# A change to a kernel

A Trainium2 kernel in Tile for eight cores. Each change is traced through the code before it is run; then its result is given, and at the end why.

## The inputs

From the reference program:

~~~python
kernel_name = 'mk_seq_postln_d1_jaxref_r8_73e5c8'
~~~

The reference program's inputs, by name, type and shape, before any split over the cores:

~~~text
L0_attn_x: bfloat16 [2, 1024, 256]
L0_attn_w_dkv: bfloat16 [256, 64]
L0_attn_w_kr: bfloat16 [256, 64]
L0_attn_w_uk: bfloat16 [64, 2048]
L0_attn_w_uv: bfloat16 [64, 2048]
L0_attn_w_dq: bfloat16 [256, 192]
L0_attn_w_qr: bfloat16 [192, 1024]
L0_attn_w_uq: bfloat16 [192, 2048]
L0_attn_w_o: bfloat16 [2048, 256]
L0_ffn_w1: bfloat16 [682, 256]
L0_ffn_w3: bfloat16 [682, 256]
L0_ffn_w2: bfloat16 [256, 682]
~~~

## The kernel

This version passes the check below. Lines that stand in the diff are not repeated here, as marked.

~~~python
# ... lines 1 to 4 stand in the diff
BF = mybir.dt.bfloat16
HF = mybir.dt.float16
F32 = mybir.dt.float32
ACT = mybir.ActivationFunctionType
ALU = mybir.AluOpType
# ... lines 10 to 71 stand in the diff
            for b in range(2):
# ... lines 73 to 153 stand in the diff
            sl = slice(j * 128, (j + 1) * 128)
            nc.tensor.matmul(ab[:, 0, 0:256], wqr[:, sl], cq[:, 0, :], start=True, stop=False)
# ... lines 156 to 276 stand in the diff
            nc.vector.bn_stats(st[:], src)
            nc.vector.bn_aggr(mv[:], st[:])
            ve = wp.tile([128, 1], F32, name="ve")
            nc.vector.tensor_scalar(out=ve[:], in0=mv[:, 1:2], scalar1=EPS, scalar2=None, op0=ALU.add)
# ... lines 281 to 325 stand in the diff
~~~

## The check

Each version is built for the chip and then run in the instruction-level simulator with its race detector on. The run must end, and the outputs must be finite and agree with the reference within bounds. A version can fail by a data race, a semaphore race, a deadlock, NaN or inf, wrong values, a read of memory that it has not written, or a refusal by the build. The simulator fills memory that was never written with NaN and refuses most reads of bytes that still belong to an earlier tile. Tile gives a tile its slot at its first write; tiles of one tag take their slots in the order in which the code first writes them, while other ready work may be reordered; a deadlock over slots is found when the kernel is built. The race detector takes semaphore waits and drains, with what follows from them, as order. Queue order serves between TensorE's matmuls and transposes, except in the row-tile case below; on another engine it does not order a compute instruction's write after an earlier compute instruction's read, whatever the distance. It also counts as data races, when nothing orders them, two engines on one PSUM bank and 32-partition quadrant, reads included; two matmuls from different row tiles of one tiling mode into one bank and quadrant; and two Pool instructions in which different Q7 cores both read or both write the same 16 partitions, the cores being counted from each operand's start partition. A wait on an engine's compute instruction covers its earlier compute instructions. Most reads of SBUF or PSUM bytes last written under another tensor's name are refused, padding included.

## Change 1, to the kernel above

~~~diff
--- before.py
+++ after.py
@@ -1,4 +1,6 @@
 import numpy as np
+import ml_dtypes
+from contextlib import ExitStack
 import concourse.bass as bass
 import concourse.tile as tile
 from concourse import mybir
@@ -10,62 +12,128 @@
 AX = mybir.AxisListType
 S = 1024
 D = 256
-H = 16
 TOK = 256
 HID = 682
-SHIFT = 58.0
+HS = 86
+SHIFT = 60.0
 SCALE = float(1.0 / np.sqrt(np.float32(192.0)))
 EPS = 1e-5
+ALL8 = ("core_a", "core_b", "hbm")
 def input_shard_spec():
-    return {"L0_attn_x": ("core_a", None, None)}
+    return {
+        "L0_attn_x": ("core_a", None, None),
+        "L0_attn_w_uq": (None, ALL8),
+        "L0_attn_w_uk": (None, ALL8),
+        "L0_attn_w_uv": (None, ALL8),
+        "L0_attn_w_o": (ALL8, None),
+        "L0_ffn_w2": (ALL8, None),
+    }
 def _tables():
     inv = 1.0 / 10000.0 ** (np.arange(0, 64, 2, dtype=np.float32) / 64.0)
     ang = np.arange(S, dtype=np.float32)[:, None] * inv[None, :].astype(np.float32)
-    c, s = np.cos(ang).T, np.sin(ang).T
-    cc = np.repeat(c, 2, axis=0)
-    ss = np.repeat(s, 2, axis=0)
+    cc = np.repeat(np.cos(ang).T, 2, axis=0)
+    ss = np.repeat(np.sin(ang).T, 2, axis=0)
     ss[0::2] *= -1.0
-    t = np.stack([np.concatenate([cc, cc]), np.concatenate([ss, ss])], axis=1)
-    return np.ascontiguousarray(t).astype(np.float32)
+    full = np.stack([np.concatenate([cc, cc]), np.concatenate([ss, ss])], axis=1)
+    keys = np.concatenate([full[0:64, :, 0:512], full[64:128, :, 512:1024]], axis=0)
+    return np.ascontiguousarray(full).astype(np.float16), np.ascontiguousarray(keys).astype(np.float16)
 def kernel(tc: tile.TileContext, ins: dict, outs: list) -> None:
     nc = tc.nc
     x = ins["L0_attn_x"]
     g = lambda n: ins["L0_attn_" + n]
     f = lambda n: ins["L0_ffn_" + n]
     out = outs[0]
-    pid = nc.sync.partition_id()
-    off = (pid % 4) * TOK
-    table = nc.inline_tensor(_tables().astype(np.float16), name="rope_tab")
-    eye = nc.inline_tensor(np.eye(128, dtype=np.float16), name="eye_tab")
-    from contextlib import ExitStack
+    groups = [list(range(8))]
+    full_np, keys_np = _tables()
+    table = nc.inline_tensor(full_np, name="rope_tab")
+    ktable = nc.inline_tensor(keys_np, name="rope_keys")
+    eye_h = nc.inline_tensor(np.eye(128, dtype=np.float16), name="eye_h")
+    eye_b = nc.inline_tensor(np.eye(128, dtype=ml_dtypes.bfloat16), name="eye_b")
+    mk = np.ones((8, 128), np.float32)
+    mk[7, 0:6] = 0.0
+    mask_t = nc.inline_tensor(mk, name="mask_t")
     with ExitStack() as es:
         cp = es.enter_context(tc.sbuf_pool(name="const", bufs=1))
         wp = es.enter_context(tc.sbuf_pool(name="work", bufs=2))
-        ppool = es.enter_context(tc.sbuf_pool(name="pt", bufs=3))
+        ppool = es.enter_context(tc.sbuf_pool(name="pt", bufs=4))
         psS = es.enter_context(tc.psum_pool(name="psS", bufs=2))
         psA = es.enter_context(tc.psum_pool(name="psA", bufs=1))
         psB = es.enter_context(tc.psum_pool(name="psB", bufs=1))
-        def ld(shape, src, name, dt=BF, eng=None):
-            t = cp.tile(shape, dt, name=name)
-            (eng or nc.sync).dma_start(out=t[:], in_=src)
-            return t
-        xb = ld([128, 8, 256], x[0].rearrange("(t p) d -> p t d", p=128), "xb")
-        wk = cp.tile([128, 2, 128], BF, name="wk")
-        nc.scalar.dma_start(out=wk[:, :, 0:64], in_=g("w_kr").rearrange("(c p) n -> p c n", p=128))
-        nc.scalar.dma_start(out=wk[:, :, 64:128], in_=g("w_dkv").rearrange("(c p) n -> p c n", p=128))
+        xb = [cp.tile([128, 4, 256], BF, name=f"xb{i}") for i in range(2)]
+        eyeb = cp.tile([128, 128], BF, name="eyeb")
+        eyeh = cp.tile([128, 128], HF, name="eyeh")
+        wuqs = cp.tile([128, 2, 256], BF, name="wuqs")
+        wuks = cp.tile([64, 256], BF, name="wuks")
+        wk = cp.tile([128, 2, 192], BF, name="wk")
         wdq = cp.tile([128, 2, 256], BF, name="wdq")
-        nc.scalar.dma_start(out=wdq[:, :, 0:192], in_=g("w_dq").rearrange("(c p) n -> p c n", p=128))
-        nc.scalar.dma_start(out=wdq[:, :, 192:256], in_=g("w_dq")[:, 128:192].rearrange("(c p) n -> p c n", p=128))
-        eyeh = ld([128, 128], eye[:, :], "eyeh", HF, nc.scalar)
-        tab = ld([128, 2, S], table[:, :, :], "tab", HF, nc.scalar)
-        xo = ld([128, 2, 256], x[0, bass.ds(off, TOK), :].rearrange("(t p) d -> p t d", p=128), "xo")
-        tabo = ld([128, 2, TOK], table[:, :, bass.ds(off, TOK)], "tabo", HF)
-        wqr = ld([128, 1024], g("w_qr")[0:128, :], "wqr")
+        kt = cp.tile([128, 2, 512], HF, name="kt")
+        qt = cp.tile([128, 2, TOK], HF, name="qt")
+        wqr = cp.tile([128, 1024], BF, name="wqr")
         wqr2 = cp.tile([128, 1024], BF, name="wqr2")
         wqr2r = cp.tile([128, 1024], BF, name="wqr2r")
+        wqrs = cp.tile([128, 1024], BF, name="wqrs")
+        wuvs = cp.tile([64, 256], BF, name="wuvs")
+        wos = cp.tile([128, 2, 256], BF, name="wos")
+        w13 = cp.tile([HS, 2, 256], BF, name="w13")
+        w2s = cp.tile([32, 688], BF, name="w2s")
+        xo = cp.tile([128, 2, 256], BF, name="xo")
+        mask = cp.tile([128, 1], F32, name="mask")
+        nc.sync.dma_start(out=xb[0][:], in_=x[0, 0:512].rearrange("(t p) d -> p t d", p=128))
+        nc.sync.dma_start(out=xb[1][:], in_=x[0, 512:1024].rearrange("(t p) d -> p t d", p=128))
+        nc.scalar.dma_start(out=eyeb[:], in_=eye_b[:, :])
+        nc.scalar.dma_start(out=wuqs[:, 0, :], in_=g("w_uq")[0:128, :])
+        nc.scalar.dma_start(out=wuqs[0:64, 1, :], in_=g("w_uq")[128:192, :])
+        nc.scalar.dma_start(out=wuqs[64:128, 1, :], in_=g("w_uq")[128:192, :])
+        nc.scalar.dma_start(out=wuks[:], in_=g("w_uk")[:, :])
+        nc.sync.dma_start(out=wk[:, :, 0:64], in_=g("w_kr").rearrange("(c p) n -> p c n", p=128))
+        nc.sync.dma_start(out=wk[:, :, 64:128], in_=g("w_dkv").rearrange("(c p) n -> p c n", p=128))
+        nc.scalar.dma_start(out=wdq[:, :, 0:192], in_=g("w_dq").rearrange("(c p) n -> p c n", p=128))
+        nc.sync.dma_start(out=wqr[:], in_=g("w_qr")[0:128, :])
+        nc.sync.dma_start(out=kt[:], in_=ktable[:, :, :])
         nc.sync.dma_start(out=wqr2[0:64, :], in_=g("w_qr")[128:192, :])
         nc.sync.dma_start(out=wqr2r[64:128, :], in_=g("w_qr")[128:192, :])
-        wqrs = cp.tile([128, 1024], BF, name="wqrs")
+        pid = nc.sync.partition_id()
+        off = (pid % 4) * TOK
+        nc.sync.dma_start(out=qt[:], in_=table[:, :, bass.ds(off, TOK)])
+        nc.sync.dma_start(out=eyeh[:], in_=eye_h[:, :])
+        nc.sync.dma_start(out=wuvs[:], in_=g("w_uv")[:, :])
+        nc.sync.dma_start(out=wos[:], in_=g("w_o").rearrange("(h p) n -> p h n", p=128))
+        hoff = nc.s_assert_within(pid * HS - (pid // 7) * 6, 0, HID - HS,
+                                  skip_runtime_bounds_check_because="pid <= 7, and pid // 7 takes the last slice back to HID - HS")
+        nc.gpsimd.memset(w2s[:, 602:608], 0.0)
+        for i, n in enumerate(("w1", "w3")):
+            nc.sync.dma_start(out=w13[:, i, :], in_=f(n)[bass.ds(hoff, HS), :])
+        nc.sync.dma_start(out=w2s[:, 0:602], in_=f("w2")[:, 0:602])
+        nc.sync.dma_start(out=w2s[:, 608:688], in_=f("w2")[:, 602:682])
+        nc.sync.dma_start(out=mask[:], in_=mask_t[bass.ds(pid, 1), :].rearrange("a p -> p a"))
+        nc.sync.dma_start(out=xo[:], in_=x[0, bass.ds(off, TOK), :].rearrange("(t p) d -> p t d", p=128))
+        mhalf = cp.tile([128, 1], F32, name="mhalf")
+        nc.gpsimd.memset(mhalf[:], -0.5)
+        ones = cp.tile([128, 128], F32, name="ones")
+        nc.gpsimd.memset(ones[:], 1.0)
+        nshift = cp.tile([128, 1], F32, name="nshift")
+        nc.gpsimd.memset(nshift[:], -SHIFT)
+        pid_pe = nc.tensor.partition_id()
+        off_pe = (pid_pe % 4) * TOK
+        wqk_all = cp.tile([128, 8, 256], HF, name="wqk_all")
+        wvo_all = cp.tile([128, 8, 256], HF, name="wvo_all")
+        wqk_own = cp.tile([128, 256], HF, name="wqk_own")
+        tT = cp.tile([128, 640], BF, name="tT")
+        p = psA.tile([128, 640], BF, name="ps_a")
+        for h in range(2):
+            for r in range(2):
+                nc.tensor.transpose(p[:, (h * 2 + r) * 128:(h * 2 + r + 1) * 128], wuqs[:, r, h * 128:(h + 1) * 128], eyeb[:])
+            nc.tensor.transpose(p[:, 512 + h * 64:576 + h * 64], wuks[:, h * 128:(h + 1) * 128], eyeb[0:64, 0:64])
+        nc.vector.tensor_copy(tT[:], p[:])
+        p = psB.tile([128, 2, 128], F32, name="ps_l")
+        for r in range(2):
+            for h in range(2):
+                nc.tensor.matmul(p[:, r, (1 - h) * 64:(2 - h) * 64], tT[:, (h * 2 + r) * 128:(h * 2 + r + 1) * 128],
+                                 tT[:, 512 + h * 64:576 + h * 64], start=True, stop=True)
+        nc.vector.tensor_copy(wqk_own[:], p[:].rearrange("p r n -> p (r n)"))
+        with tc.collective(replica_groups=groups, shared_outs=[wqk_all[:]], sems=1) as cc:
+            inc = cc.remote_dma_broadcast_einops(wqk_all[:], wqk_own[:], remote_sem=cc.sems[0], repeat="R p f -> S p R f")
+            cc.wait_inc(cc.sems[0], inc, acquire=[wqk_all[:]])
         def swap(dst, src, eng):
             d = dst.rearrange("p (i two) -> p i two", two=2)
             v = src.rearrange("p (i two) -> p i two", two=2)
@@ -73,81 +141,56 @@
                 eng.tensor_copy(d[:, :, b], v[:, :, 1 - b])
         wks = cp.tile([128, 2, 64], BF, name="wks")
         for c in range(2):
-            swap(wks[:, c, :], wk[:, c, 0:64], nc.vector)
-        for hf in range(4):
-            sl = slice(hf * 256, hf * 256 + 256)
+            swap(wks[:, c, :], wk[:, c, 0:64], nc.gpsimd)
+        nc.gpsimd.tensor_copy(wk[:, :, 128:192], wk[:, :, 64:128])
+        nc.gpsimd.tensor_copy(wdq[:, :, 192:256], wdq[:, :, 128:192])
+        for hf in range(2):
+            sl = slice(hf * 512, hf * 512 + 512)
             swap(wqrs[:, sl], wqr[:, sl], nc.gpsimd)
             swap(wqr2[64:128, sl], wqr2r[64:128, sl], nc.gpsimd)
-        wuq = ld([128, 2048], g("w_uq")[0:128, :], "wuq")
-        wuq2 = cp.tile([128, 8, 128], BF, name="wuq2")
-        rem = g("w_uq")[128:192, :].rearrange("r (j two c) -> two r j c", two=2, c=128)
-        nc.sync.dma_start(out=wuq2[0:64], in_=rem[0])
-        nc.sync.dma_start(out=wuq2[64:128], in_=rem[1])
-        wuk = ld([64, 2048], g("w_uk")[:, :], "wuk")
-        wuv = ld([64, 2048], g("w_uv")[:, :], "wuv")
-        wo = ld([128, 16, 256], g("w_o").rearrange("(h p) n -> p h n", p=128), "wo")
-        wn = []
-        for n in ("w1", "w3"):
-            t = cp.tile([128, 6, 256], BF, name=n + "n")
-            nc.gpsimd.memset(t[:, 5, :], 0.0)
-            nc.sync.dma_start(out=t[:, 0:5, :], in_=f(n)[0:640, :].rearrange("(c p) n -> p c n", p=128))
-            nc.sync.dma_start(out=t[0:42, 5, :], in_=f(n)[640:682, :])
-            wn.append(t)
-        w2n = ld([128, 2, HID], f("w2").rearrange("(c p) n -> p c n", p=128), "w2n")
-        wn.append(w2n)
-        eyeb = cp.tile([128, 128], BF, name="eyeb")
-        nc.vector.tensor_copy(eyeb[:], eyeh[:])
-        nshift = cp.tile([128, 1], F32, name="nshift")
-        nc.vector.memset(nshift[:], -SHIFT)
-        mhalf = cp.tile([128, 2], F32, name="mhalf")
-        nc.gpsimd.memset(mhalf[:], -0.5)
         xT = cp.tile([128, 2, S], BF, name="xT")
-        xoT = cp.tile([128, 2, TOK], BF, name="xoT")
-        for c in range(2):
-            p = psS.tile([128, 1024], BF, name="ps_s")
-            for t in range(8):
-                nc.tensor.transpose(p[:, t * 128:(t + 1) * 128], xb[:, t, c * 128:(c + 1) * 128], eyeb[:])
-            (nc.vector.tensor_copy if c == 0 else nc.scalar.copy)(xT[:, c, :], p[:])
-        p = psA.tile([128, 2, 256], BF, name="ps_a")
-        for c in range(2):
-            for t in range(2):
-                nc.tensor.transpose(p[:, c, t * 128:(t + 1) * 128], xo[:, t, c * 128:(c + 1) * 128], eyeb[:])
-        nc.vector.tensor_copy(xoT[:], p[:])
-        kn = cp.tile([128, S], HF, name="kn")
-        kf = cp.tile([128, S], HF, name="kf")
         for n in range(2):
-            sl = slice(n * 512, (n + 1) * 512)
-            pk = psS.tile([128, 2, 512], F32, name="ps_s")
-            for c in range(2):
-                nc.tensor.matmul(pk[:, 0, :], wk[:, c, :], xT[:, c, sl], start=c == 0, stop=c == 1)
-            for c in range(2):
-                nc.tensor.matmul(pk[0:64, 1, :], wks[:, c, :], xT[:, c, sl], start=c == 0, stop=c == 1)
-            ta = wp.tile([64, 2, 512], HF, name="kta")
-            nc.vector.tensor_tensor(out=ta[:], in0=pk[0:64], in1=tab[0:64, :, sl], op=ALU.mult)
-            nc.vector.tensor_tensor(out=kn[0:64, sl], in0=ta[:, 0], in1=ta[:, 1], op=ALU.add)
-            nc.scalar.copy(kn[64:128, sl], pk[64:128, 0, :])
-            nc.vector.tensor_copy(kf[0:64, sl], kn[64:128, sl])
-            nc.vector.tensor_copy(kf[64:128, sl], kn[0:64, sl])
-        v1 = cp.tile([128, 8, 65], HF, name="v1")
-        nc.gpsimd.memset(v1[:, :, 64:65], 1.0)
-        pv = psB.tile([128, 8, 64], F32, name="ps_l")
-        for t in range(8):
-            for c in range(2):
-                nc.tensor.matmul(pv[:, t, :], xT[:, c, t * 128:(t + 1) * 128], wk[:, c, 64:128], start=c == 0, stop=c == 1)
-        nc.scalar.copy(v1[:, :, 0:64], pv[:])
+            p = psS.tile([128, 2, 512], BF, name="ps_s")
+            for c in range(2):
+                for t in range(4):
+                    nc.tensor.transpose(p[:, c, t * 128:(t + 1) * 128], xb[n][:, t, c * 128:(c + 1) * 128], eyeb[:])
+            nc.vector.tensor_copy(xT[:, 0, n * 512:(n + 1) * 512], p[:, 0, :])
+            nc.scalar.copy(xT[:, 1, n * 512:(n + 1) * 512], p[:, 1, :])
         cq = cp.tile([128, 2, TOK], HF, name="cq")
         pc = psA.tile([128, 2, 256], F32, name="ps_a")
         for m in range(2):
             for c in range(2):
-                nc.tensor.matmul(pc[:, m, :], wdq[:, c, m * 128:(m + 1) * 128], xoT[:, c, :], start=c == 0, stop=c == 1)
+                nc.tensor.matmul(pc[:, m, :], wdq[:, c, m * 128:(m + 1) * 128], xT[:, c, bass.ds(off_pe, TOK)], start=c == 0, stop=c == 1)
         nc.vector.tensor_copy(cq[:], pc[:])
-        wukT = cp.tile([128, 16, 64], BF, name="wukT")
-        p = psS.tile([128, 16, 64], BF, name="ps_s")
-        for h in range(16):
-            nc.tensor.transpose(p[:, h, :], wuk[:, h * 128:(h + 1) * 128], eyeb[0:64, 0:64])
-        nc.scalar.copy(wukT[:], p[:])
+        kn = cp.tile([128, S], HF, name="kn")
+        kf = cp.tile([128, S], HF, name="kf")
+        pk = psS.tile([128, 2, 512], F32, name="ps_s")
+        for i, wsrc in enumerate((wk, wks)):
+            for c in range(2):
+                for n in range(2):
+                    nc.tensor.matmul(pk[n * 64:n * 64 + 64, i, :], wsrc[:, c, 0:64], xT[:, c, n * 512:(n + 1) * 512], start=c == 0, stop=c == 1)
+        pl = psS.tile([128, 2, 512], F32, name="ps_s")
+        for n in range(2):
+            for c in range(2):
+                nc.tensor.matmul(pl[:, n, :], wk[:, c, 64:192], xT[:, c, n * 512:(n + 1) * 512], start=c == 0, stop=c == 1)
+        ta = wp.tile([128, 2, 512], HF, name="kta")
+        nc.vector.tensor_tensor(out=ta[:], in0=pk[:], in1=kt[:], op=ALU.mult)
+        nc.scalar.copy(kn[64:128, :], pl[64:128].rearrange("p n k -> p (n k)"))
+        nc.vector.tensor_tensor(out=kn[0:64, 0:512], in0=ta[0:64, 0], in1=ta[0:64, 1], op=ALU.add)
+        nc.vector.tensor_tensor(out=kf[64:128, 512:1024], in0=ta[64:128, 0], in1=ta[64:128, 1], op=ALU.add)
+        nc.vector.tensor_copy(kn[0:64, 512:1024], kf[64:128, 512:1024])
+        nc.vector.tensor_copy(kf[64:128, 0:512], kn[0:64, 0:512])
+        nc.scalar.copy(kf[0:64, :], pl[0:64].rearrange("p n k -> p (n k)"))
+        v1 = cp.tile([128, 8, 65], HF, name="v1")
+        nc.gpsimd.memset(v1[:, :, 64:65], 1.0)
+        def values():
+            pv = psB.tile([128, 8, 64], F32, name="ps_l")
+            for t in range(8):
+                for c in range(2):
+                    nc.tensor.matmul(pv[:, t, :], xT[:, c, t * 128:(t + 1) * 128], wk[:, c, 64:128], start=c == 0, stop=c == 1)
+            nc.vector.tensor_copy(v1[:, :, 0:64], pv[:])
         olat = cp.tile([128, 2, 16, 64], HF, name="olat")
-        lsum = cp.tile([128, 16, 2], F32, name="lsum")
+        lsum = cp.tile([128, 2, 16], F32, name="lsum")
         qs = {}
         def qprep(j):
             ab = psA.tile([128, 2, 512], F32, name="ps_a")
@@ -156,121 +199,101 @@
             nc.tensor.matmul(ab[:, 1, 0:256], wqrs[:, sl], cq[:, 0, :], start=True, stop=False)
             nc.tensor.matmul(ab[:, 0, 0:256], wqr2[0:64, sl], cq[0:64, 1, :], start=False, stop=True)
             nc.tensor.matmul(ab[:, 1, 0:256], wqr2[64:128, sl], cq[64:128, 1, :], start=False, stop=True)
-            for i in range(2):
-                hh = 2 * j + i
-                nc.tensor.matmul(ab[:, i, 256:512], wuq[:, hh * 128:(hh + 1) * 128], cq[:, 0, :], start=True, stop=False)
-            for i in range(2):
-                r = slice(i * 64, i * 64 + 64)
-                nc.tensor.matmul(ab[:, i, 256:512], wuq2[r, j, :], cq[r, 1, :], start=False, stop=True)
-            qn = wp.tile([128, 2, 256], HF, name="qn")
-            nc.vector.tensor_copy(qn[:], ab[:, :, 256:512])
-            ta = wp.tile([128, 2, 256], HF, name="qta")
-            nc.vector.tensor_tensor(out=ta[:], in0=ab[:, :, 0:256], in1=tabo[:], op=ALU.mult)
-            pl = psB.tile([128, 256], F32, name="ps_l")
-            nc.tensor.matmul(pl[64:128, :], wukT[:, 2 * j, :], qn[:, 0, :], start=True, stop=True)
-            nc.tensor.matmul(pl[0:64, :], wukT[:, 2 * j + 1, :], qn[:, 1, :], start=True, stop=True)
-            q = wp.tile([128, 2, 256], HF, name="q", bufs=3)
-            nc.gpsimd.tensor_tensor(out=q[0:64, 0, :], in0=ta[0:64, 0, :], in1=ta[0:64, 1, :], op=ALU.add)
-            nc.gpsimd.tensor_tensor(out=q[64:128, 1, :], in0=ta[64:128, 0, :], in1=ta[64:128, 1, :], op=ALU.add)
-            nc.vector.tensor_copy(q[64:128, 0, :], pl[64:128, :])
-            nc.vector.tensor_copy(q[0:64, 1, :], pl[0:64, :])
+            pq = psB.tile([128, 256], F32, name="ps_l")
+            nc.tensor.matmul(pq[:], wqk_all[:, j, 0:128], cq[:, 0, :], start=True, stop=False)
+            nc.tensor.matmul(pq[:], wqk_all[0:64, j, 128:256], cq[0:64, 1, :], start=False, stop=True)
+            tq = wp.tile([128, 2, 256], HF, name="qta")
+            nc.vector.tensor_tensor(out=tq[:], in0=ab[:, :, 0:256], in1=qt[:], op=ALU.mult)
+            q = cp.tile([128, 2, 256], HF, name=f"qh{j}")
+            nc.gpsimd.tensor_tensor(out=q[0:64, 0, :], in0=tq[0:64, 0, :], in1=tq[0:64, 1, :], op=ALU.add)
+            nc.gpsimd.tensor_tensor(out=q[64:128, 1, :], in0=tq[64:128, 0, :], in1=tq[64:128, 1, :], op=ALU.add)
+            nc.vector.tensor_copy(q[64:128, 0, :], pq[64:128, :])
+            nc.vector.tensor_copy(q[0:64, 1, :], pq[0:64, :])
             qs[j] = q
         pts = {}
-        def scores(h):
+        def scores(h, b):
             q = qs[h // 2]
             k = kn if h % 2 == 0 else kf
-            pt = ppool.tile([128, 8, 256], BF, name="ptile")
-            for half in range(2):
-                ps = psS.tile([128, 4, 256], F32, name="ps_s")
-                for i in range(4):
-                    kb = half * 4 + i
-                    nc.tensor.matmul(ps[:, i, :], k[:, kb * 128:(kb + 1) * 128], q[:, h % 2, :], start=True, stop=True)
-                nc.scalar.activation(pt[:, half * 4:half * 4 + 4, :], ps[:], ACT.Exp, bias=nshift[:], scale=SCALE)
+            pt = ppool.tile([128, 8, 128], BF, name="ptile")
+            ps = psS.tile([128, 8, 128], F32, name="ps_s")
+            for kb in range(8):
+                nc.tensor.matmul(ps[:, kb, :], k[:, kb * 128:(kb + 1) * 128], q[:, h % 2, b * 128:(b + 1) * 128], start=True, stop=True)
+            nc.scalar.activation(pt[:], ps[:], ACT.Exp, bias=nshift[:], scale=SCALE)
             pts[h] = pt
-        def pvmm(j):
-            po = psB.tile([128, 4, 65], F32, name="ps_o")
+        def pvmm(j, b):
+            po = psB.tile([128, 2, 65], F32, name="ps_o")
             for i in range(2):
                 pt = pts.pop(2 * j + i)
-                for qb in range(2):
-                    for kb in range(8):
-                        nc.tensor.matmul(po[:, i * 2 + qb, :], pt[:, kb, qb * 128:(qb + 1) * 128], v1[:, kb, :], start=kb == 0, stop=kb == 7)
-            ls = lsum[:, 2 * j:2 * j + 2, :]
-            nc.vector.tensor_copy(ls, po[:, :, 64].rearrange("p (i b) -> p i b", i=2))
-            rc = wp.tile([128, 4], F32, name="rc")
-            nc.vector.reciprocal(rc[:], po[:, :, 64])
-            nc.vector.tensor_tensor(
-                out=olat[:, :, 2 * j:2 * j + 2, :].rearrange("p b i l -> p i b l"),
-                in0=po[:, :, 0:64].rearrange("p (i b) l -> p i b l", i=2),
-                in1=rc[:].rearrange("p (i b) -> p i b", i=2).unsqueeze(3).to_broadcast([128, 2, 2, 64]),
-                op=ALU.mult)
-        qprep(0)
-        for j in range(8):
-            scores(2 * j)
-            if j + 1 < 8:
-                qprep(j + 1)
-            scores(2 * j + 1)
-            if j > 0:
-                pvmm(j - 1)
-        pvmm(7)
-        wuvT = cp.tile([128, 16, 64], BF, name="wuvT")
-        p = psS.tile([128, 16, 64], BF, name="ps_s")
-        for h in range(16):
-            nc.tensor.transpose(p[:, h, :], wuv[:, h * 128:(h + 1) * 128], eyeb[0:64, 0:64])
-        nc.vector.tensor_copy(wuvT[:], p[:])
-        wvo = cp.tile([128, 8, 256], HF, name="wvo")
-        for j in range(8):
-            p = psA.tile([128, 256], F32, name="ps_a")
+                for kb in range(8):
+                    nc.tensor.matmul(po[:, i, :], pt[:, kb, :], v1[:, kb, :], start=kb == 0, stop=kb == 7)
+            nc.vector.tensor_copy(lsum[:, b, 2 * j:2 * j + 2], po[:, :, 64])
+            rc = wp.tile([128, 2], F32, name="rc")
+            nc.vector.reciprocal(rc[:], lsum[:, b, 2 * j:2 * j + 2])
+            nc.vector.tensor_tensor(out=olat[:, b, 2 * j:2 * j + 2, :], in0=po[:, :, 0:64],
+                                    in1=rc[:].unsqueeze(2).to_broadcast([128, 2, 64]), op=ALU.mult)
+        sc = cp.tile([128, 8], F32, name="sc")
+        neg = cp.tile([128, 3], F32, name="neg")
+        part = cp.tile([128, 3], F32, name="part")
+        part_all = cp.tile([128, 8, 3], F32, name="part_all")
+        ffn_own = cp.tile([128, 536], BF, name="ffn_own")
+        ffn_all = cp.tile([128, 8, 536], BF, name="ffn_all")
+        w13T = cp.tile([128, 4, 688], BF, name="w13T")
+        def prep_wvo():
+            wuvT = cp.tile([128, 128], BF, name="wuvT")
+            p = psB.tile([128, 128], BF, name="ps_o")
+            for h in range(2):
+                nc.tensor.transpose(p[:, h * 64:h * 64 + 64], wuvs[:, h * 128:(h + 1) * 128], eyeb[0:64, 0:64])
+            nc.vector.tensor_copy(wuvT[:], p[:])
+            p = psB.tile([128, 256], F32, name="ps_o")
+            for h in range(2):
+                nc.tensor.matmul(p[h * 64:h * 64 + 64, :], wuvT[:, h * 64:h * 64 + 64], wos[:, h, :], start=True, stop=True)
+            wvo_own = cp.tile([128, 256], HF, name="wvo_own")
+            nc.vector.tensor_copy(wvo_own[:], p[:])
+            nc.gpsimd.memset(part[:], 0.0)
+            with nc.allow_low_precision(reason="fp32 sums"):
+                for i in range(2):
+                    nc.vector.tensor_reduce(part[0:HS, i:i + 1], w13[:, i, :], axis=AX.X, op=ALU.add, apply_absolute_value=True)
+                nc.vector.tensor_reduce(part[0:32, 2:3], w2s[:], axis=AX.X, op=ALU.add, apply_absolute_value=True)
+            nc.vector.tensor_scalar(out=part[:, 0:2], in0=part[:, 0:2], scalar1=mask[:, 0:1], scalar2=None, op0=ALU.mult)
+            with tc.collective(replica_groups=groups, shared_outs=[wvo_all[:], part_all[:]], sems=1) as cc:
+                inc = cc.remote_dma_broadcast_einops(wvo_all[:], wvo_own[:], remote_sem=cc.sems[0], repeat="R p f -> S p R f")
+                inc += cc.remote_dma_broadcast_einops(part_all[:], part[:], remote_sem=cc.sems[0], repeat="R p f -> S p R f")
+                cc.wait_inc(cc.sems[0], inc, acquire=[wvo_all[:], part_all[:]])
+        def prep_ffn():
+            tot = wp.tile([128, 3], F32, name="tot")
+            nc.vector.tensor_reduce(tot[:], part_all[:].rearrange("p r k -> p k r"), axis=AX.X, op=ALU.add)
+            p3 = psB.tile([128, 3], F32, name="ps_o")
+            nc.tensor.matmul(p3[:], ones[:], tot[:], start=True, stop=True)
+            nc.vector.tensor_scalar(out=sc[:, 0:3], in0=p3[:], scalar1=1.0 / (HID * D), scalar2=None, op0=ALU.mult)
+            nc.vector.tensor_scalar(out=sc[:, 3:6], in0=sc[:, 0:3], scalar1=0.5, scalar2=None, op0=ALU.mult)
+            nc.vector.tensor_scalar(out=neg[:], in0=sc[:, 0:3], scalar1=-0.5, scalar2=None, op0=ALU.mult)
+            nc.vector.tensor_tensor(out=sc[:, 6:7], in0=sc[:, 0:1], in1=sc[:, 1:2], op=ALU.mult)
+            nc.vector.tensor_tensor(out=sc[:, 6:7], in0=sc[:, 6:7], in1=sc[:, 5:6], op=ALU.mult)
+            q13 = cp.tile([HS, 2, 256], BF, name="q13")
+            q2 = cp.tile([32, 688], BF, name="q2")
+            for i, (src, dst, n) in enumerate(((w13[:, 0, :], q13[:, 0, :], HS), (w13[:, 1, :], q13[:, 1, :], HS), (w2s[:], q2[:], 32))):
+                lo = wp.tile([128, 688], BF, name="lo")
+                m = src.shape[1]
+                nc.vector.tensor_scalar(out=lo[0:n, 0:m], in0=src, scalar1=neg[0:n, i:i + 1], scalar2=None, op0=ALU.is_lt)
+                nc.vector.tensor_scalar(out=dst, in0=src, scalar1=sc[0:n, 3 + i:4 + i], scalar2=None, op0=ALU.is_gt)
+                nc.vector.tensor_tensor(out=dst, in0=dst, in1=lo[0:n, 0:m], op=ALU.subtract)
+            p = psB.tile([128, 4, HS], BF, name="ps_o")
             for i in range(2):
-                nc.tensor.matmul(p[i * 64:i * 64 + 64, :], wuvT[:, 2 * j + i, :], wo[:, 2 * j + i, :], start=True, stop=True)
-            nc.vector.tensor_copy(wvo[:, j, :], p[:])
-        part = cp.tile([128, 3], F32, name="part")
-        ones = cp.tile([128, 128], F32, name="ones")
-        nc.gpsimd.memset(ones[:], 1.0)
-        for i, t in enumerate(wn):
-            nc.vector.tensor_reduce(part[:, i:i + 1], t[:].rearrange("p a b -> p (a b)"), axis=AX.X, op=ALU.add, apply_absolute_value=True)
-        psum3 = psB.tile([128, 3], F32, name="ps_l")
-        nc.tensor.matmul(psum3[:], ones[:], part[:], start=True, stop=True)
-        sc = cp.tile([128, 8], F32, name="sc")
-        nc.vector.tensor_scalar(out=sc[:, 0:3], in0=psum3[:], scalar1=1.0 / (HID * D), scalar2=None, op0=ALU.mult)
-        nc.vector.tensor_scalar(out=sc[:, 3:6], in0=sc[:, 0:3], scalar1=0.5, scalar2=None, op0=ALU.mult)
-        neg = cp.tile([128, 3], F32, name="neg")
-        nc.vector.tensor_scalar(out=neg[:], in0=sc[:, 0:3], scalar1=-0.5, scalar2=None, op0=ALU.mult)
-        nc.vector.tensor_tensor(out=sc[:, 6:7], in0=sc[:, 0:1], in1=sc[:, 1:2], op=ALU.mult)
-        nc.vector.tensor_tensor(out=sc[:, 6:7], in0=sc[:, 6:7], in1=sc[:, 5:6], op=ALU.mult)
-        wq = []
-        for i, t in enumerate(wn):
-            n = 1536 if i < 2 else 2 * HID
-            fl = t[:].rearrange("p a b -> p (a b)")
-            b_ = wp.tile([128, 1536], BF, name="junk")
-            nc.vector.tensor_scalar(out=b_[:, 0:n], in0=fl, scalar1=neg[:, i:i + 1], scalar2=None, op0=ALU.is_lt)
-            a_ = cp.tile([128, n], BF, name=f"wq{i}")
-            nc.vector.tensor_scalar(out=a_[:], in0=fl, scalar1=sc[:, 3 + i:4 + i], scalar2=None, op0=ALU.is_gt)
-            nc.vector.tensor_tensor(out=a_[:], in0=a_[:], in1=b_[:, 0:n], op=ALU.subtract)
-            wq.append(a_)
-        w13T = []
-        for i in range(2):
-            src = wq[i][:].rearrange("p (a b) -> p a b", a=6)
-            d = cp.tile([128, 2, 768], BF, name=f"wT{i}")
-            for c in range(2):
-                p = psS.tile([128, 1024], BF, name="ps_s")
-                for k in range(6):
-                    nc.tensor.transpose(p[:, k * 128:(k + 1) * 128], src[:, k, c * 128:(c + 1) * 128], eyeb[:])
-                nc.vector.tensor_copy(d[:, c, :], p[:, 0:768])
-            w13T.append(d)
-        w2T = cp.tile([128, 6, 256], BF, name="w2T")
-        src = wq[2][:].rearrange("p (a b) -> p a b", a=2)
-        for k in range(6):
-            m = min(128, HID - k * 128)
-            p = psS.tile([128, 256], BF, name="ps_s")
-            for c in range(2):
-                nc.tensor.transpose(p[0:m, c * 128:(c + 1) * 128], src[:, c, k * 128:k * 128 + m], eyeb[:])
-            nc.scalar.copy(w2T[0:m, k, :], p[0:m, :])
-        oT = cp.tile([128, 8, 256], HF, name="oT")
-        for qb in range(2):
-            p = psS.tile([128, 8, 128], HF, name="ps_s")
-            for j in range(8):
-                nc.tensor.transpose(p[:, j, :], olat[:, qb, 2 * j:2 * j + 2, :].rearrange("p h l -> p (h l)"), eyeh[:])
-            nc.vector.tensor_copy(oT[:, :, qb * 128:(qb + 1) * 128], p[:])
+                for c in range(2):
+                    nc.tensor.transpose(p[:, c * 2 + i, :], q13[:, i, c * 128:(c + 1) * 128], eyeb[0:HS, 0:HS])
+            nc.vector.tensor_copy(ffn_own[:, 0:344], p[:].rearrange("p a b -> p (a b)"))
+            p = psB.tile([128, 6, 32], BF, name="ps_o")
+            for k in range(6):
+                m = min(128, 688 - k * 128)
+                nc.tensor.transpose(p[0:m, k, :], q2[:, k * 128:k * 128 + m], eyeb[0:32, 0:32])
+            nc.gpsimd.memset(ffn_own[:, 504:536], 0.0)
+            nc.vector.tensor_copy(ffn_own[:, 344:504], p[:, 0:5, :].rearrange("p a b -> p (a b)"))
+            nc.vector.tensor_copy(ffn_own[0:48, 504:536], p[0:48, 5, :])
+            with tc.collective(replica_groups=groups, shared_outs=[ffn_all[:]], sems=1) as cc:
+                inc = cc.remote_dma_broadcast_einops(ffn_all[:], ffn_own[:], remote_sem=cc.sems[0], repeat="R p f -> S p R f")
+                cc.wait_inc(cc.sems[0], inc, acquire=[ffn_all[:]])
+            for a in range(4):
+                nc.gpsimd.tensor_copy(w13T[:, a, :].rearrange("p (r h) -> p r h", r=8), ffn_all[:, :, a * HS:(a + 1) * HS])
         def layernorm(dst, src):
             st = wp.tile([128, 6], F32, name="st")
             mv = wp.tile([128, 2], F32, name="mv")
@@ -281,45 +304,74 @@
             rs = wp.tile([128, 1], F32, name="rs")
             nc.gpsimd.tensor_tensor(out=rs[:], in0=ve[:], in1=mhalf[:, 0:1], op=ALU.pow)
             nc.vector.tensor_scalar(out=dst, in0=src, scalar1=mv[:, 0:1], scalar2=rs[:], op0=ALU.subtract, op1=ALU.mult)
-        x1 = cp.tile([128, 2, 256], F32, name="x1")
-        x1h = cp.tile([128, 2, 256], HF, name="x1h")
-        x1T = cp.tile([128, 2, 256], HF, name="x1T")
-        for qb in range(2):
+        every = [cp.tile([128, 8, 256], BF, name=f"every{b}") for b in range(2)]
+        def tail(b):
+            oT = wp.tile([128, 8, 128], HF, name="oT")
+            p = psA.tile([128, 8, 128], HF, name="ps_a")
+            for j in range(8):
+                nc.tensor.transpose(p[:, j, :], olat[:, b, 2 * j:2 * j + 2, :].rearrange("p h l -> p (h l)"), eyeh[:])
+            nc.vector.tensor_copy(oT[:], p[:])
             p = psA.tile([128, 256], F32, name="ps_a")
             for j in range(8):
-                nc.tensor.matmul(p[:], oT[:, j, qb * 128:(qb + 1) * 128], wvo[:, j, :], start=j == 0, stop=j == 7)
+                nc.tensor.matmul(p[:], oT[:, j, :], wvo_all[:, j, :], start=j == 0, stop=j == 7)
             xa = wp.tile([128, 256], F32, name="xa")
-            nc.vector.tensor_tensor(out=xa[:], in0=p[:], in1=xo[:, qb, :], op=ALU.add)
-            layernorm(x1[:, qb, :], xa[:])
-            nc.vector.tensor_copy(x1h[:, qb, :], x1[:, qb, :])
+            nc.vector.tensor_tensor(out=xa[:], in0=p[:], in1=xo[:, b, :], op=ALU.add)
+            x1 = wp.tile([128, 256], F32, name="x1")
+            layernorm(x1[:], xa[:])
+            x1h = wp.tile([128, 256], HF, name="x1h")
+            nc.vector.tensor_copy(x1h[:], x1[:])
+            x1T = wp.tile([128, 2, 128], HF, name="x1T")
             p = psB.tile([128, 2, 128], HF, name="ps_l")
             for c in range(2):
-                nc.tensor.transpose(p[:, c, :], x1h[:, qb, c * 128:(c + 1) * 128], eyeh[:])
-            nc.vector.tensor_copy(x1T[:, :, qb * 128:(qb + 1) * 128], p[:])
-        gT = cp.tile([128, 6, 256], BF, name="gT")
-        for k in range(6):
-            m = min(128, HID - k * 128)
-            p = psS.tile([128, 2, 512], F32, name="ps_s")
-            for i in range(2):
-                for c in range(2):
-                    nc.tensor.matmul(p[0:m, i, 0:256], w13T[i][:, c, k * 128:k * 128 + m], x1T[:, c, :], start=c == 0, stop=c == 1)
-            th = wp.tile([128, 256], F32, name="th")
-            nc.scalar.activation(th[0:m], p[0:m, 0, 0:256], ACT.Tanh, scale=sc[0:m, 3:4])
-            nc.vector.scalar_tensor_tensor(out=th[0:m], in0=th[0:m], scalar=1.0, in1=p[0:m, 0, 0:256], op0=ALU.add, op1=ALU.mult)
-            nc.vector.tensor_tensor(out=gT[0:m, k, :], in0=th[0:m], in1=p[0:m, 1, 0:256], op=ALU.mult)
-        y = cp.tile([128, 2, 256], BF, name="y")
-        for qb in range(2):
-            p = psA.tile([128, 256], F32, name="ps_a")
+                nc.tensor.transpose(p[:, c, :], x1h[:, c * 128:(c + 1) * 128], eyeh[:])
+            nc.vector.tensor_copy(x1T[:], p[:])
+            gT = wp.tile([128, 6, 128], BF, name="gT")
+            th = wp.tile([128, 6, 128], F32, name="th")
+            for half in range(2):
+                p = psA.tile([128, 2, 512], F32, name="ps_a")
+                for kk in range(3):
+                    k = half * 3 + kk
+                    m = min(128, 688 - k * 128)
+                    for i in range(2):
+                        for c in range(2):
+                            nc.tensor.matmul(p[0:m, i, kk * 128:(kk + 1) * 128], w13T[:, c * 2 + i, k * 128:k * 128 + m], x1T[:, c, :], start=c == 0, stop=c == 1)
+                for (lo, hi, m) in ((0, 3, 128),) if half == 0 else ((0, 2, 128), (2, 3, 48)):
+                    hs = slice(half * 3 + lo, half * 3 + hi)
+                    h1 = p[0:m, 0, lo * 128:hi * 128].rearrange("p (k t) -> p k t", t=128)
+                    h3 = p[0:m, 1, lo * 128:hi * 128].rearrange("p (k t) -> p k t", t=128)
+                    nc.scalar.activation(th[0:m, hs, :], h1, ACT.Tanh, scale=sc[0:m, 3:4])
+                    nc.vector.scalar_tensor_tensor(out=th[0:m, hs, :], in0=th[0:m, hs, :], scalar=1.0, in1=h1, op0=ALU.add, op1=ALU.mult)
+                    nc.vector.tensor_tensor(out=gT[0:m, hs, :], in0=th[0:m, hs, :], in1=h3, op=ALU.mult)
+            p = psB.tile([128, 256], F32, name="ps_l")
             for k in range(6):
-                m = min(128, HID - k * 128)
-                nc.tensor.matmul(p[:], gT[0:m, k, qb * 128:(qb + 1) * 128], w2T[0:m, k, :], start=k == 0, stop=k == 5)
+                m = min(128, 688 - k * 128)
+                nc.tensor.matmul(p[:], gT[0:m, k, :], ffn_all[0:m, :, 344 + k * 32:376 + k * 32], start=k == 0, stop=k == 5)
             xa = wp.tile([128, 256], F32, name="xa")
-            nc.vector.scalar_tensor_tensor(out=xa[:], in0=p[:], scalar=sc[:, 6:7], in1=x1[:, qb, :], op0=ALU.mult, op1=ALU.add)
-            layernorm(y[:, qb, :], xa[:])
-        every = cp.tile([128, 8, 512], BF, name="every")
-        with tc.collective(replica_groups=[list(range(8))], shared_outs=[every[:]], sems=1) as cc:
-            (recv,) = cc.sems
-            cc.remote_dma_broadcast_einops(every[:], y[:].rearrange("p b n -> p (b n)"), remote_sem=recv, repeat="R p f -> S p R f")
-            cc.wait_inc(recv, 16, acquire=[every[:]])
-        nc.sync.dma_start(out=out[:, :, :].flatten_outer_dims().rearrange("(r b p) n -> p r b n", r=8, b=2),
-                          in_=every[:].rearrange("p r (b n) -> p r b n", b=2))
+            nc.vector.scalar_tensor_tensor(out=xa[:], in0=p[:], scalar=sc[:, 6:7], in1=x1[:], op0=ALU.mult, op1=ALU.add)
+            y = cp.tile([128, 256], BF, name=f"y{b}")
+            layernorm(y[:], xa[:])
+            with tc.collective(replica_groups=groups, shared_outs=[every[b][:]], sems=1) as cc:
+                inc = cc.remote_dma_broadcast_einops(every[b][:], y[:], remote_sem=cc.sems[0], repeat="R p f -> S p R f")
+                cc.wait_inc(cc.sems[0], inc, acquire=[every[b][:]])
+            nc.sync.dma_start(out=out[:, :, :].flatten_outer_dims().rearrange("(r b p) n -> b p r n", r=8, b=2)[b], in_=every[b][:])
+        qprep(0)
+        values()
+        for j in range(8):
+            scores(2 * j, 0)
+            if j + 1 < 8:
+                qprep(j + 1)
+            scores(2 * j + 1, 0)
+            if j > 0:
+                pvmm(j - 1, 0)
+            if j == 2:
+                prep_wvo()
+            if j == 4:
+                prep_ffn()
+        for j in range(8):
+            scores(2 * j, 1)
+            scores(2 * j + 1, 1)
+            pvmm((j - 1) % 8, 0 if j == 0 else 1)
+            if j == 1:
+                tail(0)
+        pvmm(7, 1)
+        tail(1)
~~~

### Trace

1. The diff, hunk by hunk.
 - Header: imports, `HS=86`, `SHIFT=60.0`, input shards for w_uq, w_uk, w_uv, w_o and w2, and fp16 tables with a key table split over partition halves.
 - Setup: new constants, register offsets `hoff` and `off_pe`, an early `wqk` product, and a broadcast into `wqk_all`.
 - Keys: `xb` in two halves; `pk`/`pl` under `ps_s`; `cq` read from `xT` at a register offset.
 - `qprep`, `scores(h, b)`, `pvmm(j, b)`: half the queries at a time, `ptile` bufs=4, `qh{j}` kept in the const pool.
 - `prep_wvo` and `prep_ffn`: `ps_o` tiles, two collectives.
 - `tail(b)`: psA and psB tiles, one collective per half, and a new order of calls.

2. PSUM space. `ps_s` is two slots of [128,2,512] F32, 4 banks. `ps_a` is one slot of 2 banks. `ps_l` (largest `pv`, 8·64·4 = 2048 B) and `ps_o` (largest [128,256] F32, 1024 B) take a bank each. The total is 4+2+1+1 = 8, exactly what exists.

3. The wqk product. `wuqs[:, r, h*128...]` transposed gives [dh, latent]; r=1 holds rows 128–191 twice, so all 128 rows are written by the three DMAs. `wuks` is [64,256] and its transposes fill columns 512–639, so `tT[:]<-p[:]` reads only written columns. The product for h=0 goes to columns 64:128 and h=1 to 0:64. In `qprep`, `pq[64:128]` goes to `q[64:128, 0]` (even head) and `pq[0:64]` to `q[0:64, 1]` (odd head). These face `kn[64:128]` and `kf[0:64]`, the latents. The halves agree.

4. Does the K=64 matmul in `pq` double-count the duplicated rows? It uses `wqk_all[0:64, j, 128:256]` with `cq[0:64, 1, :]`, rows 128–191 once. Row tiles: K=128 then K=64 at row 0 are different tiling modes. `wqr2[64:128]` writes `ab[:, 1]`, a different bank from `wqr2[0:64]`. No two row tiles of one mode meet in a bank.

5. Key groups. The loop `for c ... for n` opens n=0 and n=1 at once in one bank i, at partitions 0–63 and 64–127. The Trainium skill's PSUM page makes a `first_mm` clear the bank only on the quadrants written, and calls groups in different quadrants independent. So neither start erases the other. The table `keys` holds tokens 0–511 on rows 0–63 and 512–1023 on rows 64–127, matching `pk`. Then `kn[0:64, 512:1024]` copies `kf[64:128, 512:1024]`, and `kf[64:128, 0:512]` copies `kn[0:64, 0:512]`: both key tiles are full. `wk[:, c, 64:192]` needs columns 128:192, written by the gpsimd copy.

6. Two engines on one bank: the `xT` source `p` is [128,2,512] BF = 2048 B, one bank. VectorE reads `p[:, 0, :]` while ScalarE reads `p[:, 1, :]`. Is this a collision? It would be unsynchronised. Both go through one tile, and Tile serialises any same-bank pair of two engines within a tensor. The same rule covers the Tanh and VectorE reads of `h1` in `tail`. It costs time, not correctness.

7. Pool instructions. `q[0:64, 0]` and `q[64:128, 1]` from `tq` start at 0 and 64, so core 0 takes partitions 0–15 in one and 64–79 in the other. They share no partition. Full-width Pool instructions start at partition 0: the 128-partition ones use `wk`, `wks`, `wdq`, `wqr`, `wqrs`, `ffn_own`, `ffn_all`, `w13T`, the constants and the layernorm columns. Whatever the bytes, one of them and one from 64 that both read or both write a 16-partition group have to be ordered. `qta` slots rotate with the same pattern.

8. `ptile` slots. First loop at j: `pts` 2j-2, 2j-1, 2j and 2j+1 are live, 4 of 4, then `pvmm(j-1, 0)` frees two. Second loop, j=0: `scores(0,1)` and `scores(1,1)` take the slots of heads 12 and 13, freed by `pvmm(6,0)` at j=7. Then `pvmm(7,0)` pops 14 and 15. j=1: heads 2 and 3 enter, `pvmm(0,1)` pops 0 and 1, and `tail(0)` follows with `olat[:, 0]` complete. The end is `pvmm(7,1)`. No dictionary key is overwritten before it is popped.

9. Single-slot tags. `ps_l`: wqk, `pq` 0, `pv`, `pq` 1..7, then the tails; every reader precedes the next writer. `ps_o`: `pvmm(0,0)`, `pvmm(1,0)`, prep_wvo's two, `pvmm(2,0)`, `pvmm(3,0)`, then `p3`, which waits for the `part_all` collective issued at j=2. That collective's inputs (`w13`, `w2s`, `mask`, `wuvs`, `wos`) need nothing later, so no cycle forms.

10. Hidden slices. Ranks 0–6 take 86r..86r+85; rank 7 takes 602-6 = 596..681. Positions 602–607 duplicate 596–601, where `memset(w2s[:, 602:608], 0.0)` gives zero weight and column 608 is hidden 602. The sums multiply rows 0–5 of rank 7 by a zero mask. `688-640=48` matches `p[0:48, 5, :]` and `ffn_all[0:48, ...]`, so `w2s`, `q2` and `ffn_own` are written throughout.

11. `prep_ffn` layout: block a = c*2+i agrees with `w13T[:, c * 2 + i, ...]`. Transposes start at multiples of 172 B, word aligned, with an even 86 count. The down matmul's moving operand [m, 8, 32] has 256 elements per partition against `p` [128,256]; d = 32r+row, matching the row shard. The printed lines do not show whether the builder compares ranks of operands; the Trainium skill does not say.

12. Collectives. `prep_wvo` sends two broadcasts on one semaphore and waits for the sum `inc`, so an intermediate count cannot pass the wait. `acquire` names both destinations. The return value of the broadcast and the builder's division in `pid // 7` are not shown; nothing printed contradicts them.

13. `tail`: at half=1 the reads are `p[0:128, i, 0:256]` and `p[0:48, i, 256:384]`, all written. Groups in each bank finish before the next starts. The output view `(r b p) n -> b p r n` indexed by b is [128,8,256], like `every[b]`. `wp` tiles rotate over two slots in order.

14. Numerics. `SHIFT=60` scales numerator and `lsum` alike, and bf16 `pt` keeps fp32's exponent range. fp16 rounding of `wqk` replaces rounding of `qn` and bf16 `wukT`, of similar or smaller size. Thresholds are the same fp32 means in another summation order.

15. Weighing. No certain fault appears. The riskiest new access is the two-engine read of one bank in step 6, closed because both copies read the one tile `p`, whose same-bank accesses are serialised. What remains open is builder behaviour for the register arithmetic and operand ranks. The forecast is that the version passes.

Verdict before the run: it passes the check (chance of passing: 75 in 100).

### Result

The version passed the check.

## Why change 1 passed

A near version deadlocked:

~~~text
concourse.bass_interp.DeadlockException: Deadlock detected!
Tile ptile_699 (needed by I-709, InstActivation from kernel.py::221) is waiting for a slot of tag 'ptile' (without tag= or offset=, a tile's tag is its name) of pool 'pt' (bufs=4); all of that tag's slots are held by ptile_536, ptile_562, ptile_641, ptile_667.
Tile ps_s_758 (needed by I-759, InstMatmult from kernel.py::220) is waiting for a slot of tag 'ps_s' (without tag= or offset=, a tile's tag is its name) of pool 'psS' (bufs=2); all of that tag's slots are held by ps_s_700, ps_s_726.
[cut]
~~~

From that version to this one:

~~~diff
--- before.py
+++ after.py
@@ -205,5 +205,5 @@
             tq = wp.tile([128, 2, 256], HF, name="qta")
             nc.vector.tensor_tensor(out=tq[:], in0=ab[:, :, 0:256], in1=qt[:], op=ALU.mult)
-            q = cp.tile([128, 2, 256], HF, name=f"q{j}")
+            q = cp.tile([128, 2, 256], HF, name=f"qh{j}")
             nc.gpsimd.tensor_tensor(out=q[0:64, 0, :], in0=tq[0:64, 0, :], in1=tq[0:64, 1, :], op=ALU.add)
             nc.gpsimd.tensor_tensor(out=q[64:128, 1, :], in0=tq[64:128, 0, :], in1=tq[64:128, 1, :], op=ALU.add)
~~~

The near version broke by a tag collision in the pool `const`, which has `bufs=1`. An unnamed tag is the tile's name, as the message says. `prep_ffn` creates `q2 = cp.tile([32, 688], BF, name="q2")`. The line `name=f"qh{j}"` gives the query tiles `qh0` to `qh7`, so none meets it.

The near version named them `f"q{j}"`. The query tile of `qprep(2)` took the only slot of tag `q2`, and `scores(5, 1)`, at j = 2 of the second loop, still reads it. `prep_ffn`, called at j = 4, cannot write its own `q2`, so its third `ps_o` tile (after `p3` and the transposes of `q13`), which takes the transposes of `q2`, cannot be written. Tiles of one tag are first written in code order, so `pvmm(4, 0)` waits for that single `ps_o` slot.

No further `ptile` is then freed. Heads 8 to 11 likely hold the four slots, and head 12's activation waits (`ptile_699`). The `ps_s` tiles of heads 12 and 13 likely hold both slots while `ps_s_758` waits. `scores(5, 1)` lies behind them, which closes the cycle. The `q2` line itself is likely in the cut part. The deadlock is found while building, so that version gives no program.

On a chip. No chip run of this version is shown, and a pass in the simulator leaves that open.

The trace in hindsight. The forecast was right, but the decisive check was missing: step 1 records "`qh{j}` kept in the const pool", and no step compares tile names within that pool. Step 9's "no cycle forms" covers only the `part_all` inputs; it stops at `p3` and skips the two later `ps_o` tiles, at the last of which the near version stuck. Step 14's "rounding of `qn` and bf16 `wukT`" is half wrong: `wukT` was a transposed bf16 copy of bf16 weights, which rounds nothing. Step 7's list of "the 128-partition ones" omits the memsets of `v1` and `part`. Steps 11 and 12 left operand ranks, the broadcast's return value and `pid // 7` open; the pass settles them for the builder and simulator.

To carry over. When tiles without `tag=`, `offset=` or a `bufs=` of their own get generated names in a `bufs=1` pool, list every name the pattern produces against the pool's other names: a match shares one slot, and if the first tile is read late, the second's writer can block a single-slot PSUM tag and close a cycle.
